# A change to a kernel

A Trainium2 kernel in raw Bass. Each change is traced through the code before it is run; then its result is given, and at the end why.

## The inputs

From the reference program:

~~~python
kernel_name = 'mk_conv_preact_d1_conv_nchw64_r2_bae7de'
_drawn_inputs = setup_inputs
def setup_inputs(seed: int=0):
    np.random.seed(seed)
    _w = jnp.asarray
    def _rec_inputs():
        import jax
        import jax.numpy as jnp
        _gk = jax.random.key(seed)
        x = -9.26e-05 + 0.9999 * jax.random.normal(jax.random.fold_in(_gk, 1), (16, 32, 96, 96), jnp.float32)
        return x
    x = _rec_inputs()
    def _L0_conv_setup():
        import jax, jax.numpy as jnp
        import numpy as np
        NUM_FEAT = 32
        N_EXPERTS = 7
        RES_SCALE = 1.0
        def _conv2d_same(x_nchw, w_oihw, b):
            y = jax.lax.conv_general_dilated(x_nchw, w_oihw, window_strides=(1, 1), padding='SAME', dimension_numbers=('NCHW', 'OIHW', 'NCHW'))
            return y + b[None, :, None, None]
        key = jax.random.key(seed)
        ks = jax.random.split(key, 12)
        B, C, H, W = (16, NUM_FEAT, 96, 96)
        s = 0.05
        inp = {'x': jax.random.normal(ks[0], (B, C, H, W), jnp.float32), 'conv1_w': jax.random.normal(ks[1], (C, C, 3, 3), jnp.float32) * s, 'conv1_b': jax.random.normal(ks[2], (C,), jnp.float32) * s, 'conv2_w': jax.random.normal(ks[3], (C, C, 3, 3), jnp.float32) * s, 'conv2_b': jax.random.normal(ks[4], (C,), jnp.float32) * s, 'experts_w1': jax.random.normal(ks[5], (N_EXPERTS, C, C, 3, 3), jnp.float32) * s, 'experts_b1': jax.random.normal(ks[6], (N_EXPERTS, C), jnp.float32) * s, 'experts_w2': jax.random.normal(ks[7], (N_EXPERTS, C, C, 3, 3), jnp.float32) * s, 'experts_b2': jax.random.normal(ks[8], (N_EXPERTS, C), jnp.float32) * s, 'gate_w': jax.random.normal(ks[9], (N_EXPERTS, C), jnp.float32) * (1.0 / np.sqrt(C)), 'gate_b': jax.random.normal(ks[10], (N_EXPERTS,), jnp.float32) * 0.01}
        return inp
    _L0_conv_all = _L0_conv_setup()
    _L0_conv_in = {k: v for k, v in _L0_conv_all.items() if k in ('conv1_w', 'conv1_b', 'conv2_w', 'conv2_b', 'experts_w1', 'experts_b1', 'experts_w2', 'experts_b2', 'gate_w', 'gate_b')}
    del _L0_conv_all
    return {'x': x, 'L0_conv_conv1_w': _L0_conv_in['conv1_w'], 'L0_conv_conv1_b': _L0_conv_in['conv1_b'], 'L0_conv_conv2_w': _L0_conv_in['conv2_w'], 'L0_conv_conv2_b': _L0_conv_in['conv2_b'], 'L0_conv_experts_w1': _L0_conv_in['experts_w1'], 'L0_conv_experts_b1': _L0_conv_in['experts_b1'], 'L0_conv_experts_w2': _L0_conv_in['experts_w2'], 'L0_conv_experts_b2': _L0_conv_in['experts_b2'], 'L0_conv_gate_w': _L0_conv_in['gate_w'], 'L0_conv_gate_b': _L0_conv_in['gate_b']}
def setup_inputs(seed=0):
    import zlib
    import numpy as np
    out = dict(_drawn_inputs(seed))
    spreads = {}
    factors = {'L0_conv_conv1_b': 3.598,
     'L0_conv_experts_b1': 8.0,
     'L0_conv_experts_b2': 5.905,
     'L0_conv_gate_w': 64.0,
     'L0_conv_gate_b': 36.976}
    for name, (base, spread) in spreads.items():
        noise = np.random.default_rng([zlib.crc32(name.encode()), seed]).standard_normal(out[name].shape)
        drawn = base * np.exp(spread * noise) if base else spread * noise
        out[name] = jnp.asarray(drawn.astype(out[name].dtype))
    for name, factor in factors.items():
        out[name] = (out[name] * factor).astype(out[name].dtype)
    return out
~~~

## The kernel

This version passes the check below. Parts that the changes do not touch are left out, as marked.

~~~python
from contextlib import ExitStack
import concourse.bass as bass
from concourse import mybir
F32 = mybir.dt.float32
F16 = mybir.dt.float16
ALU = mybir.AluOpType
ACT = mybir.ActivationFunctionType
AX_X = mybir.AxisListType.X
P = 128
EPS = 1e-5
WS = 16.0
HS = 0.25
STRAIGHT, CROSSED = 0, 1
HI, LO = 0, 1
PRODUCTS = ((HI, HI), (HI, LO), (LO, HI))
WSETS = 3
RING = 6
# ... lines 18 to 23 stand in the diff
    def plus(self, n):
        return Sample(self.i, self.c + n)
# ... lines 26 to 29 left out
    def parity(self):
# ... lines 31 to 37 left out
    def known(self, value):
        return isinstance(self.i, int) and self.number == value
    def at_least(self, value):
        if not isinstance(self.i, int):
            assert self.c >= value or self.c + (LAPS - 1) * RING < value
        return self.c >= value
def build(nc, x, w1, b1, w2, b2, ew1, eb1, ew2, eb2, gw, gb, out):
    N, C, H, W = x.shape
    E = ew1.shape[0]
    G = P // C
    NB = H // G
    NS = NB + 1
    RP = W + 2
    GRP = 5
    SPG = NS // GRP
    PIX = NB * W
    TAPS = 3 * 2 * C
# ... lines 55 to 57 left out
    SC = PIX // STAT
# ... lines 59 to 61 left out
    with ctx:
        def sb(name, shape, dt=F32):
            return ctx.enter_context(nc.sbuf_tensor(name, shape, dt))
        def sem(name):
            return ctx.enter_context(nc.semaphore(name))
        img = [sb(f"img{i}", [P, NB, W]) for i in range(RING)]
        xh = [sb(f"xh{i}", [P, NB, W]) for i in range(2)]
        a1 = [sb(f"a1_{i}", [P, 2, NB, RP], F16) for i in range(2)]
        c1 = [sb(f"c1_{i}", [P, 2, NS, RP], F16) for i in range(2)]
        a2 = [sb(f"a2_{i}", [P, 2, NS, RP], F16) for i in range(2)]
        c2 = [sb(f"c2_{i}", [P, 2, NB, RP], F16) for i in range(2)]
        hid = [sb(f"hid{i}", [P, SPG, W]) for i in range(2)]
        natural = sb("natural", [P, 2, 2, C * 9])
        padded = sb("padded", [P, 2, 2, 3, 5, C])
        bank = sb("bank", [P, E1, 2, TAPS + 1])
# ... lines 77 to 79 left out
        table = sb("table", [P, 3 * E + 2])
        gbias = sb("gbias", [P, E])
# ... lines 82 to 90 left out
        mv = [sb(f"mv{i}", [P, 2]) for i in range(RING)]
        col = [sb(f"col{i}", [P, 16]) for i in range(RING)]
        logit = [sb(f"logit{i}", [P, E]) for i in range(RING)]
# ... lines 94 to 100 stand in the diff
        pset = ctx.enter_context(nc.psum_tensor("pset", [P, 512], F32))
        x_in = [sem(f"x_in{i}") for i in range(RING)]
        crossed1 = [sem(f"crossed1_{i}") for i in range(RING)]
        crossed1_high = [sem(f"crossed1_high{i}") for i in range(EARLY)]
        crossed2 = sem("crossed2")
        stored = [sem(f"stored{i}") for i in range(RING)]
        x_half = [sem(f"x_half{i}") for i in range(EARLY)]
        w_in = [sem(f"w_in{v}") for v in range(2)]
        s_in = sem("s_in")
        ident_ok = sem("ident_ok")
        table_ok = sem("table_ok")
        pads_ok = sem("pads_ok")
        small_ok = sem("small_ok")
        table_ps = sem("table_ps")
        padded_ok = [sem(f"padded_ok{v}") for v in range(2)]
# ... lines 116 to 122 stand in the diff
        coef_ok = sem("coef_ok")
        xh_ok = sem("xh_ok")
        hi1_ok = sem("hi1_ok")
        lo1_ok = sem("lo1_ok")
        gwp_ok = sem("gwp_ok")
        gate_ps = sem("gate_ps")
        logit_ok = sem("logit_ok")
        expo_ok = sem("expo_ok")
        bias_ok = sem("bias_ok")
        mix_step = sem("mix_step")
        mix_ok = sem("mix_ok")
        whi_ok = sem("whi_ok")
        w_ok = sem("w_ok")
        res_ok = sem("res_ok")
        conv1_ps = sem("conv1_ps")
        hid_ok = sem("hid_ok")
        lo2_ok = sem("lo2_ok")
# ... lines 140 to 143 left out
        class Link:
            def __init__(self, eng, s):
                self.eng, self.sem, self.base, self.n = eng, s, 0, 0
            def __call__(self, ins):
                ins.then_inc(self.sem, 1)
                self.n += 1
                self.eng.wait_ge(self.sem, self.base + self.n)
        def halves(t):
# ... lines 152 to 164 stand in the diff
            t = s.plus(offset)
            if not isinstance(t.i, int):
                assert t.c >= first and t.c + (LAPS - 1) * RING < N
                step(t, *args)
            elif first <= t.number < N:
                step(t, *args)
        def schedule(slot, eng, begin, first, last, link=None, per_slot=0):
# ... lines 172 to 187 left out
        def _(sp):
            xv = x.rearrange("n c (k g) w -> n g c k w", g=G)
            ov = out.rearrange("n c (k g) w -> n g c k w", g=G)
            def load(t):
                if early(t):
                    for arrived, b0 in ((x_half[t.ring], 0), (x_in[t.ring], NB // 2)):
                        for g in range(G):
                            sp.dma_start(img[t.ring][g * C:(g + 1) * C, b0:b0 + NB // 2, :],
                                         xv[t.number, g, :, b0:b0 + NB // 2, :]).then_inc(arrived, 16)
                    return
                if not isinstance(t.i, int) or t.at_least(RING):
                    sp.wait_ge(stored[t.ring], STORE * (t.lap + 1))
# ... lines 200 to 202 left out
            def store(t, half):
# ... lines 204 to 207 left out
                for g0, g1 in pieces:
                    b0, b1 = g0 * SPG, min(g1 * SPG, NB)
                    sp.wait_ge(fin_ok, t.number * GRP + g1)
                    for g in range(G):
                        sp.dma_start(ov[t.number, g, :, b0:b1, :],
                                     img[t.ring][g * C:(g + 1) * C, b0:b1, :]).then_inc(stored[t.ring], 16)
            def cross1(t):
                if early(t):
                    parts = ((hi1_ok, HI, LO, crossed1_high[t.ring]), (lo1_ok, LO, 2, crossed1[t.ring]))
                else:
                    parts = ((lo1_ok, HI, 2, crossed1[t.ring]),)
                for ready, p0, p1, done in parts:
                    sp.wait_ge(ready, t.number + 1)
                    for half, d0 in ((0, 0), (1, 1)):
# ... lines 222 to 235 stand in the diff
                run(cross1, s, 0, 0)
                run(store, s, -2, 0, 0)
                run(store, s, -2, 0, 1)
            schedule(slot, sp, -2, 2, 17)
            for b in range(RING):
                images = len(range(b, N, RING)) + (2 if b == (N - 1) % RING else 1)
                sp.wait_ge(stored[b], STORE * images)
        @block.tensor
        def _(pe):
            pe.wait_ge(ident_ok, 1)
            def transpose_table():
                pe.wait_ge(small_ok, 1)
# ... lines 248 to 254 stand in the diff
                    pe.wait_ge(wt_act if n % 2 == 0 else wt_dve, (n - 4) // 2 + 1)
                for j in range(3):
                    kw, row = divmod(part * 3 + j, 2)
                    last = nc.tensor.transpose(
                        pg[n % 4][:, j * P:(j + 1) * P],
                        padded[:, v, eg, kw, 1 - row:5 - row, :].rearrange("p h c -> p (h c)"),
# ... lines 261 to 266 stand in the diff
                pe.wait_ge(lo1_ok, s.number + 1)
                pe.wait_ge(crossed1[s.ring], 32 * (s.lap + 1))
            def gather_rows(t):
                pe.wait_ge(mv_ok, t.number + 1)
                nc.tensor.matmul(pstat[:, 0:3 * G], same[:, :],
                                 triples[t.parity][:, :, :].rearrange("p g a -> p (g a)"),
# ... lines 273 to 282 stand in the diff
                        for side, (kind, tile, b0, nb, at) in enumerate(sides):
                            last = nc.tensor.matmul(
                                pg[g][side * 64:side * 64 + 64, at:at + nb * W].rearrange("p (b w) -> p b w", w=W),
                                wts[s.c % WSETS][kind][:, v, weight, kw * 64:(kw + 1) * 64],
                                tile[:, image, b0:b0 + nb, kw:kw + W],
# ... lines 288 to 293 stand in the diff
                    if early(s):
                        pe.wait_ge(crossed1_high[s.ring], 32)
                    else:
# ... lines 297 to 312 stand in the diff
                    pe.wait_ge(crossed2, s.number + 1)
                if s.at_least(N - 1):
                    pe.wait_ge(fin_ok, (s.number - 1) * GRP + g + 1)
# ... lines 316 to 381 stand in the diff
                nc.scalar.activation(expo[t.ring][:, :], logit[t.ring][:, :], ACT.Exp,
                                     bias=c[:, NMAX:NMAX + 1],
                                     accum_out=c[:, ESUM:ESUM + 1]).then_inc(expo_ok, 1)
            def weights_high(t):
                act.wait_ge(mix_ok, t.number + 1)
                if t.at_least(WSETS):
# ... lines 388 to 398 stand in the diff
                if not (s.known(0) and g < 2):
                    act.wait_ge(lo2_ok, s.number * GRP + g - 1)
                if g == 0 and s.at_least(2):
# ... lines 402 to 417 stand in the diff
                    act.wait_ge(lo2_ok, (t.number + 1) * GRP)
                    if t.at_least(2):
                        act.wait_ge(conv2_ps, (t.number - 1) * GRP)
                d, a = (halves(k[t.parity])[half].rearrange("p a b w -> p a (b w)").bitcast(F32) for k in (c2, a2))
                first = (1 - half) * RP // 2
# ... lines 423 to 467 stand in the diff
            nc.vector.memset(ones[:, :], 1.0)
            nc.vector.memset(padded[:, :, :, :, 0:5:4, :].rearrange("p v e k h c -> p (v e k) h c"), 0.0)
            def statistics(t):
# ... lines 471 to 475 left out
                for j in range(STAT):
                    if early(t) and j == STAT // 2:
                        dve.wait_ge(x_in[t.ring], LOAD)
                    last = nc.vector.bn_stats(stats[t.ring][:, j, :], flat[:, j * SC:(j + 1) * SC])
                link(last)
            def aggregate(t):
                link(nc.vector.bn_aggr(mv[t.ring][:, :], stats[t.ring][:, :, :].rearrange("p a b -> p (a b)")))
                nc.vector.tensor_scalar(triples[t.parity][:, :, 1], row[:, 0, :], mv[t.ring][:, 0:1], None, ALU.mult)
                nc.vector.tensor_scalar(triples[t.parity][:, :, 2], row[:, 1, :], mv[t.ring][:, 1:2], None,
                                        ALU.mult).then_inc(mv_ok, 1)
            def channel_moments(t):
                c = col[t.ring]
                dve.wait_ge(rows_ps, t.number + 1)
                nc.vector.tensor_copy(c[:, NUMBER:NUMBER + 1], pstat[:, 0:1])
                link(nc.vector.bn_aggr(c[:, MEAN:VAR + 1], pstat[:, 0:3 * G]))
# ... lines 491 to 505 stand in the diff
            def softmax_out(t):
# ... lines 507 to 523 stand in the diff
                    out=mix[:, (e + 1) % 2, :, :], in0=bank[:, e, :, :], scalar=gate[t.ring][:, e:e + 1],
                    in1=bank[:, E, :, :] if e == 0 else mix[:, e % 2, :, :],
                    op0=ALU.mult, op1=ALU.add).then_inc(mix_step if e < E - 1 else mix_ok, 1)
            def biases(t):
                dve.wait_ge(mix_ok, t.number + 1)
# ... lines 529 to 537 stand in the diff
                link(nc.vector.tensor_tensor(st[:, :, LO, :], mix[:, E % 2, :, 0:TAPS], st[:, :, HI, :],
                                             ALU.subtract))
                for a, b in ((0, 1), (1, 0)):
                    last = nc.vector.tensor_copy(halves(cr)[a].rearrange("p v a b -> p (v a b)"),
                                                 halves(st)[b].rearrange("p v a b -> p (v a b)"))
# ... lines 543 to 552 stand in the diff
                if g == 0:
                    dve.wait_ge(res_ok, s.number + 1)
                b0, b1 = g * SPG, min((g + 1) * SPG, NB)
                r = img[s.ring][:, b0:b1, :]
                nc.vector.scalar_tensor_tensor(
                    out=r, in0=pg[g][:, 0:(b1 - b0) * W].rearrange("p (b w) -> p b w", w=W),
                    scalar=1.0 / (WS * HS), in1=r, op0=ALU.mult, op1=ALU.add).then_inc(fin_ok, 1)
# ... lines 560 to 563 left out
            def pad_kernels(v):
                dve.wait_ge(w_in[v], 16 * 3)
                for eg in range(2):
                    last = nc.vector.tensor_copy(padded[:, v, eg, :, 1:4, :],
                                             natural[:, v, eg, :].rearrange("p (c h w) -> p w h c", c=C, h=3))
                last.then_inc(padded_ok[v], 1)
            def row_constants():
                dve.wait_ge(ident_ok, 1)
                link(nc.vector.tensor_reduce(pick[:, :], ident[:, :].rearrange("p (g c) -> p c g", g=G), AX_X, ALU.add))
                for g in range(G):
                    nc.vector.tensor_copy(same[:, g * C:(g + 1) * C], pick[:, :])
                link(nc.vector.tensor_reduce(row[:, 0, :], ident[:, :].rearrange("p (g c) -> p g c", g=G), AX_X, ALU.add))
                link(nc.vector.tensor_scalar(row[:, 1, :], row[:, 0, :], float(PIX), None, ALU.mult))
                for i in range(2):
                    last = nc.vector.tensor_copy(triples[i][:, :, 0], row[:, 1, :])
                link(last)
# ... lines 580 to 694 stand in the diff
            nc.gpsimd.memset(minus_half[:, :], -0.5)
            for b in range(RING):
                nc.gpsimd.memset(free[0:1, b:b + 1], 0.0).then_inc(stored[b], STORE)
            link(nc.gpsimd.memset(small[:, :, :], 0.0))
# ... lines 699 to 705 left out
            nc.gpsimd.dma_start(gbias[:, :], gb.rearrange("(a e) -> a e", a=1).to_broadcast([P, E])).then_inc(s_in, 16)
            for straight, shifted in ((a1, c1), (a2, a2)):
                for i in range(2):
                    link(nc.gpsimd.memset(straight[i][:, :, :, 0:RP:RP - 1], 0.0))
                    last = nc.gpsimd.memset(shifted[i][:, :, 0:NS:NS - 1, :], 0.0)
                last.then_inc(pads_ok, 1)
            def coefficients(t):
                c = col[t.ring]
# ... lines 714 to 746 stand in the diff
    import numpy as _np
# ... lines 748 to 761 left out
~~~

## The check

Each version is built for the chip and then run in the instruction-level simulator with its race detector on. The run must end, and the outputs must be finite and agree with the reference within bounds. A version can fail by a data race, a semaphore race, a deadlock, NaN or inf, wrong values, a read of memory that it has not written, or a refusal by the build. The simulator fills memory that was never written with NaN and refuses most reads of bytes that still belong to an earlier tile. The race detector takes semaphore waits and drains, with what follows from them, as order. Queue order serves between TensorE's matmuls and transposes, except in the row-tile case below; on another engine it does not order a compute instruction's write after an earlier compute instruction's read, whatever the distance. It also counts as data races, when nothing orders them, two engines on one PSUM bank and 32-partition quadrant, reads included; two matmuls from different row tiles of one tiling mode into one bank and quadrant; and two Pool instructions in which different Q7 cores both read or both write the same 16 partitions, the cores being counted from each operand's start partition. A wait on an engine's compute instruction covers its earlier compute instructions. Most reads of SBUF or PSUM bytes last written under another tensor's name are refused, padding included.

## Change 1, to the kernel above

~~~diff
--- before.py
+++ after.py
@@ -18,6 +18,7 @@
 LAPS = 2
 EARLY = 2
 WARM = 7
+PARTS = 4
 class Sample:
     def __init__(self, i, c):
         self.i, self.c = i, c
@@ -94,7 +95,7 @@
         expo = [sb(f"expo{i}", [P, E]) for i in range(RING)]
         gwp = [sb(f"gwp{i}", [P, E]) for i in range(RING)]
         gate = [sb(f"gate{i}", [P, E]) for i in range(RING)]
-        NUMBER, VEPS, NMEAN, RSTD, NBIAS, RS1, RB, B1, POOLED, NMAX, ESUM, RSUM, MEAN, VAR = range(14)
+        NUMBER, VEPS, NMEAN, RSTD, NBIAS, RS1, RB, B1, POOLED, NMAX, ESUM, RSUM, MEAN, VAR, SCALED, B2 = range(16)
         pg = [ctx.enter_context(nc.psum_tensor(f"pg{i}", [P, 512], F32)) for i in range(GRP)]
         pstat = ctx.enter_context(nc.psum_tensor("pstat", [P, 512], F32))
         pgate = ctx.enter_context(nc.psum_tensor("pgate", [P, 512], F32))
@@ -116,7 +117,6 @@
         wt_ps = sem("wt_ps")
         wt_act = sem("wt_act")
         wt_dve = sem("wt_dve")
-        bank_ok = sem("bank_ok")
         mv_ok = sem("mv_ok")
         rows_ps = sem("rows_ps")
         veps_ok = sem("veps_ok")
@@ -152,13 +152,6 @@
             return t[0:P // 2], t[P // 2:P]
         def g_parity(s, g):
             return (s.c * GRP + g) % 2
-        def group_pieces(g):
-            j0, j1 = g * SPG, (g + 1) * SPG
-            if g == 0:
-                return ((P - C, P, 0, 1), (0, P, 1, j1))
-            if g == GRP - 1:
-                return ((0, P, j0, j1 - 1), (0, P - C, j1 - 1, j1))
-            return ((0, P, j0, j1),)
         def early(t):
             return isinstance(t.i, int) and t.number < EARLY
         def run(step, s, offset, first, *args):
@@ -222,14 +215,6 @@
                         sp.dma_start(halves(c1[t.parity])[half][:, p0:p1, d0:d0 + NB, :].rearrange("p a b w -> p a (b w)"),
                                      halves(a1[t.parity])[half][:, p0:p1].rearrange("p a b w -> p a (b w)")
                                      ).then_inc(done, 16)
-            def load_kernels():
-                for v, ew, bw in ((1, ew2, w2), (0, ew1, w1)):
-                    kernels = ew.rearrange("e o c h w -> (e o) (c h w)")
-                    sp.dma_start(natural[:, v, 0, :], kernels[0:P, :]).then_inc(w_in[v], 16)
-                    sp.dma_start(natural[0:(E - 4) * C, v, 1, :], kernels[P:E * C, :]).then_inc(w_in[v], 16)
-                    sp.dma_start(natural[(E - 4) * C:P, v, 1, :],
-                                 bw.rearrange("o c h w -> o (c h w)")).then_inc(w_in[v], 16)
-            load_kernels()
             load(Sample(0, 0))
             def slot(s):
                 run(load, s, 2, 1)
@@ -248,7 +233,7 @@
                 nc.tensor.transpose(pset[:, 0:32], small[:, :, :].rearrange("p g c -> p (g c)"),
                                     ident[0:32, 0:32]).then_inc(table_ps, 1)
             def transpose_kernels(n):
-                v, eg, part = 1 - n // 4, n // 2 % 2, n % 2
+                v, eg, part = n // 4, n // 2 % 2, n % 2
                 if n % 4 == 0:
                     pe.wait_ge(padded_ok[v], 1)
                 if n >= 4:
@@ -261,6 +246,7 @@
                         ident[:, :])
                 last.then_inc(wt_ps, 1)
             def warm_up():
+                pe.wait_ge(whi_ok, 1)
                 for _ in range(WARM):
                     nc.tensor.matmul(pset[:, P:2 * P], ident[:, :], same[:, :], start=True, stop=True)
             def wait_low_part(s):
@@ -273,10 +259,12 @@
                                  start=True, stop=True).then_inc(rows_ps, 1)
             def logits(t):
                 pe.wait_ge(gwp_ok, t.number + 1)
+                if not t.known(0):
+                    pe.wait_ge(logit_ok, t.number)
                 nc.tensor.matmul(pgate[:, 0:E], ones[:, :], gwp[t.ring][:, :],
                                  start=True, stop=True).then_inc(gate_ps, 1)
-            def group(v, s, g, *sides):
-                for image, weight in PRODUCTS:
+            def products(v, s, g, pairs, *sides):
+                for image, weight in pairs:
                     if early(s) and v == 0 and g == 0 and image == LO:
                         wait_low_part(s)
                     for kw in range(3):
@@ -288,6 +276,11 @@
                                 start=(image, weight, kw) == (HI, HI, 0),
                                 stop=(image, weight, kw) == (*PRODUCTS[-1], 2))
                 return last
+            def conv1_sides(s, g):
+                lo = g * SPG
+                skip = 1 if g == 0 else 0
+                return ((STRAIGHT, a1[s.parity], lo - 1 + skip, SPG - skip, skip * W),
+                        (CROSSED, c1[s.parity], lo, SPG, 0))
             def conv1_group(s, g):
                 if g == 0:
                     pe.wait_ge(w_ok, s.number + 1)
@@ -297,16 +290,19 @@
                         wait_low_part(s)
                 if s.at_least(2):
                     pe.wait_ge(fin_ok, (s.number - 2) * GRP + g + 1)
-                elif s.at_least(1):
+                else:
                     pe.wait_ge(hid_ok, g + 1)
-                elif g == 0:
-                    pe.wait_ge(wt_act, 4)
-                    pe.wait_ge(wt_dve, 4)
-                lo = g * SPG
-                skip = 1 if g == 0 else 0
-                group(0, s, g,
-                      (STRAIGHT, a1[s.parity], lo - 1 + skip, SPG - skip, skip * W),
-                      (CROSSED, c1[s.parity], lo, SPG, 0)).then_inc(conv1_ps, 1)
+                products(0, s, g, PRODUCTS, *conv1_sides(s, g)).then_inc(conv1_ps, 1)
+            def first_conv1():
+                s = Sample(0, 0)
+                pe.wait_ge(w_ok, 1)
+                pe.wait_ge(crossed1_high[0], 32)
+                pe.wait_ge(wt_act, 4)
+                pe.wait_ge(wt_dve, 4)
+                for g in range(GRP):
+                    products(0, s, g, PRODUCTS[:2], *conv1_sides(s, g))
+                for g in range(GRP):
+                    products(0, s, g, PRODUCTS[2:], *conv1_sides(s, g)).then_inc(conv1_ps, 1)
             def conv2_group(s, g):
                 if g == 0:
                     pe.wait_ge(lo2_ok, (s.number + 1) * GRP)
@@ -316,66 +312,72 @@
                 else:
                     pe.wait_ge(hid_ok, (s.number + 1) * GRP + g + 1)
                 n = min(SPG, NB - g * SPG)
-                group(1, s, g,
+                products(1, s, g, PRODUCTS,
                       (CROSSED, c2[s.parity], g * SPG, n, 0),
                       (STRAIGHT, a2[s.parity], g * SPG + 1, n, 0)).then_inc(conv2_ps, 1)
-            for n in range(6):
+            for n in range(8):
                 transpose_kernels(n)
             gather_rows(Sample(0, 0))
-            transpose_kernels(6)
             transpose_table()
-            transpose_kernels(7)
             logits(Sample(0, 0))
             gather_rows(Sample(0, 1))
             logits(Sample(0, 1))
             warm_up()
-            conv1_group(Sample(0, 0), 0)
-            conv1_group(Sample(0, 0), 1)
-            conv1_group(Sample(0, 0), 2)
+            first_conv1()
+            conv1_group(Sample(0, 1), 0)
             gather_rows(Sample(0, 2))
-            conv1_group(Sample(0, 0), 3)
-            conv1_group(Sample(0, 0), 4)
-            conv1_group(Sample(0, 1), 0)
+            conv1_group(Sample(0, 1), 1)
+            conv1_group(Sample(0, 1), 2)
+            conv1_group(Sample(0, 1), 3)
             logits(Sample(0, 2))
-            conv1_group(Sample(0, 1), 1)
             def slot(s):
                 run(conv1_group, s, 0, 2, 0)
                 run(conv1_group, s, 0, 2, 1)
-                run(conv1_group, s, 0, 1, 2)
-                run(logits, s, 1, 3)
-                run(conv1_group, s, 0, 1, 3)
+                run(conv1_group, s, 0, 2, 2)
+                run(conv1_group, s, 0, 2, 3)
                 run(gather_rows, s, 2, 3)
                 run(conv1_group, s, 0, 1, 4)
                 run(conv2_group, s, -1, 0, 0)
                 run(conv2_group, s, -1, 0, 1)
+                run(logits, s, 2, 3)
                 run(conv2_group, s, -1, 0, 2)
                 run(conv2_group, s, -1, 0, 3)
                 run(conv2_group, s, -1, 0, 4)
-            schedule(slot, pe, -2, 2, 16)
+            schedule(slot, pe, 1, 2, 16)
         @block.scalar
         def _(act):
+            def load_kernels():
+                for v, ew, bw in ((0, ew1, w1), (1, ew2, w2)):
+                    kernels = ew.rearrange("e o c h w -> (e o) (c h w)")
+                    act.dma_start(natural[:, v, 0, :], kernels[0:P, :]).then_inc(w_in[v], 16)
+                    act.dma_start(natural[0:(E - 4) * C, v, 1, :], kernels[P:E * C, :]).then_inc(w_in[v], 16)
+                    act.dma_start(natural[(E - 4) * C:P, v, 1, :],
+                                  bw.rearrange("o c h w -> o (c h w)")).then_inc(w_in[v], 16)
             def copy_kernels(n):
-                v, eg, part = 1 - n // 4, n // 2 % 2, n % 2
+                v, eg, part = n // 4, n // 2 % 2, n % 2
                 act.wait_ge(wt_ps, n + 1)
-                nc.scalar.copy(bank[:, 4 * eg:4 * eg + 4, v, part * 96:part * 96 + 96]
-                               .rearrange("p e (j o) -> p e j o", j=3),
-                               pg[n % 4][:, 0:3 * P].rearrange("p (j e o) -> p e j o", j=3, e=4)).then_inc(wt_act, 1)
+                nc.scalar.mul(bank[:, 4 * eg:4 * eg + 4, v, part * 96:part * 96 + 96]
+                              .rearrange("p e (j o) -> p e j o", j=3),
+                              pg[n % 4][:, 0:3 * P].rearrange("p (j e o) -> p e j o", j=3, e=4),
+                              WS).then_inc(wt_act, 1)
             def normalise(t):
                 c = col[t.ring]
                 act.wait_ge(coef_ok, t.number + 1)
                 if t.at_least(2):
                     act.wait_ge(lo1_ok, t.number - 1)
                 nc.scalar.activation(xh[t.parity][:, :, :], img[t.ring][:, :, :], ACT.Identity,
-                                     bias=c[:, NBIAS:NBIAS + 1], scale=c[:, RSTD:RSTD + 1],
-                                     accum_out=c[:, POOLED:POOLED + 1]).then_inc(xh_ok, 1)
+                                     bias=c[:, NBIAS:NBIAS + 1], scale=c[:, RSTD:RSTD + 1]).then_inc(xh_ok, 1)
+            def high_rows(t, b0, b1):
+                c = col[t.ring]
+                return nc.scalar.activation(a1[t.parity][:, HI, b0:b1, 1:1 + W], img[t.ring][:, b0:b1, :],
+                                            ACT.Identity, bias=c[:, NBIAS:NBIAS + 1], scale=c[:, RSTD:RSTD + 1])
             def high_part(t):
-                c = col[t.ring]
+                act.wait_ge(coef_ok, t.number + 1)
                 if t.at_least(2):
                     act.wait_ge(conv1_ps, (t.number - 1) * GRP)
                 else:
                     act.wait_ge(pads_ok, 1)
-                nc.scalar.activation(a1[t.parity][:, HI, :, 1:1 + W], img[t.ring][:, :, :], ACT.Identity,
-                                     bias=c[:, NBIAS:NBIAS + 1], scale=c[:, RSTD:RSTD + 1]).then_inc(hi1_ok, 1)
+                high_rows(t, 0, NB).then_inc(hi1_ok, 1)
             def exponentials(t):
                 act.wait_ge(logit_ok, t.number + 1)
                 c = col[t.ring]
@@ -388,11 +390,6 @@
                     act.wait_ge(conv2_ps, (t.number - WSETS + 1) * GRP)
                 nc.scalar.copy(wts[t.c % WSETS][STRAIGHT][:, :, HI, :],
                                mix[:, E % 2, :, 0:TAPS]).then_inc(whi_ok, 1)
-            def residual(t):
-                c = col[t.ring]
-                act.wait_ge(bias_ok, t.number + 1)
-                nc.scalar.activation(img[t.ring][:, :, :], img[t.ring][:, :, :], ACT.Identity,
-                                     bias=c[:, RB:RB + 1], scale=c[:, RS1:RS1 + 1]).then_inc(res_ok, 1)
             def hidden(s, g):
                 c = col[s.ring]
                 act.wait_ge(conv1_ps, s.number * GRP + g + 1)
@@ -402,16 +399,11 @@
                     act.wait_ge(conv2_ps, (s.number - 1) * GRP)
                 elif g == 0:
                     act.wait_ge(pads_ok, 2)
-                pieces = group_pieces(g)
-                dst = ((hid[g_parity(s, g)], None), (a2[s.parity], HI))
-                for tile, part in dst:
-                    for p0, p1, j0, j1 in pieces:
-                        n0 = j0 - g * SPG
-                        n1 = j1 - g * SPG
-                        o = tile[p0:p1, n0:n1, :] if part is None else tile[p0:p1, part, j0:j1, 1:1 + W]
-                        last = nc.scalar.activation(
-                            o, pg[g][p0:p1, n0 * W:n1 * W].rearrange("p (b w) -> p b w", w=W), ACT.Relu,
-                            bias=c[p0:p1, B1:B1 + 1], scale=HS / WS)
+                j0, j1 = g * SPG, (g + 1) * SPG
+                for o in (hid[g_parity(s, g)][:, :, :], a2[s.parity][:, HI, j0:j1, 1:1 + W]):
+                    last = nc.scalar.activation(
+                        o, pg[g][:, 0:SPG * W].rearrange("p (b w) -> p b w", w=W), ACT.Relu,
+                        bias=c[:, B1:B1 + 1], scale=HS / WS)
                 last.then_inc(hid_ok, 1)
             def cross2(t, half):
                 if half == 0:
@@ -423,45 +415,33 @@
                 last = nc.scalar.copy(d, a[:, :, first:first + NB * RP // 2])
                 if half == 1:
                     last.then_inc(crossed2, 1)
-            copy_kernels(0)
-            copy_kernels(2)
-            copy_kernels(4)
-            copy_kernels(6)
+            load_kernels()
+            for n in range(0, 8, 2):
+                copy_kernels(n)
+            act.wait_ge(coef_ok, 1)
+            act.wait_ge(pads_ok, 1)
+            high_rows(Sample(0, 0), 0, NB // 2)
+            exponentials(Sample(0, 0))
+            high_rows(Sample(0, 0), NB // 2, NB).then_inc(hi1_ok, 1)
             normalise(Sample(0, 0))
-            high_part(Sample(0, 0))
-            exponentials(Sample(0, 0))
-            normalise(Sample(0, 1))
             weights_high(Sample(0, 0))
             exponentials(Sample(0, 1))
-            residual(Sample(0, 0))
             high_part(Sample(0, 1))
-            hidden(Sample(0, 0), 0)
-            hidden(Sample(0, 0), 1)
-            hidden(Sample(0, 0), 2)
+            normalise(Sample(0, 1))
             weights_high(Sample(0, 1))
-            hidden(Sample(0, 0), 3)
-            normalise(Sample(0, 2))
-            hidden(Sample(0, 0), 4)
-            hidden(Sample(0, 1), 0)
-            high_part(Sample(0, 2))
-            cross2(Sample(0, 0), 0)
-            cross2(Sample(0, 0), 1)
-            exponentials(Sample(0, 2))
-            hidden(Sample(0, 1), 1)
             def slot(s):
-                run(hidden, s, -1, 1, 2)
-                run(hidden, s, -1, 1, 3)
-                run(normalise, s, 1, 3)
-                run(hidden, s, -1, 1, 4)
-                run(weights_high, s, 0, 2)
-                run(high_part, s, 1, 3)
-                run(residual, s, -1, 1)
-                run(hidden, s, 0, 2, 0)
-                run(hidden, s, 0, 2, 1)
-                run(cross2, s, -1, 1, 0)
-                run(cross2, s, -1, 1, 1)
-                run(exponentials, s, 1, 3)
-            schedule(slot, act, -1, 3, 16)
+                run(hidden, s, 0, 0, 0)
+                run(hidden, s, 0, 0, 1)
+                run(hidden, s, 0, 0, 2)
+                run(hidden, s, 0, 0, 3)
+                run(normalise, s, 2, 2)
+                run(hidden, s, 0, 0, 4)
+                run(weights_high, s, 1, 2)
+                run(high_part, s, 2, 2)
+                run(cross2, s, 0, 0, 0)
+                run(cross2, s, 0, 0, 1)
+                run(exponentials, s, 2, 2)
+            schedule(slot, act, 0, 2, 15)
         @block.vector
         def _(dve):
             link = Link(dve, dve_link)
@@ -491,15 +471,11 @@
                 nc.vector.tensor_scalar(c[:, NMEAN:NMEAN + 1], c[:, MEAN:MEAN + 1], -1.0, None, ALU.mult)
                 nc.vector.tensor_scalar(c[:, VEPS:VEPS + 1], c[:, VAR:VAR + 1], EPS, None,
                                         ALU.add).then_inc(veps_ok, 1)
-            def pooled_times_gate(t):
-                dve.wait_ge(xh_ok, t.number + 1)
-                nc.vector.tensor_scalar(gwp[t.ring][:, :], table[:, 0:E],
-                                        col[t.ring][:, POOLED:POOLED + 1], None, ALU.mult).then_inc(gwp_ok, 1)
             def softmax_in(t):
                 c = col[t.ring]
                 dve.wait_ge(gate_ps, t.number + 1)
                 link(nc.vector.scalar_tensor_tensor(out=logit[t.ring][:, :], in0=pgate[:, 0:E],
-                                                    scalar=1.0 / (H * W), in1=gbias[:, :],
+                                                    scalar=1.0 / G, in1=gbias[:, :],
                                                     op0=ALU.mult, op1=ALU.add))
                 nc.vector.tensor_reduce(c[:, NMAX:NMAX + 1], logit[t.ring][:, :], AX_X, ALU.max,
                                         negate=True).then_inc(logit_ok, 1)
@@ -507,17 +483,12 @@
                 c = col[t.ring]
                 dve.wait_ge(expo_ok, t.number + 1)
                 link(nc.vector.reciprocal(c[:, RSUM:RSUM + 1], c[:, ESUM:ESUM + 1]))
-                link(nc.vector.tensor_scalar(gate[t.ring][:, 0:E], expo[t.ring][:, :], c[:, RSUM:RSUM + 1], WS,
-                                             ALU.mult, ALU.mult))
-            def low_part(t):
-                dve.wait_ge(hi1_ok, t.number + 1)
-                if t.known(EARLY):
-                    dve.wait_ge(lo1_ok, EARLY)
-                nc.vector.tensor_tensor(a1[t.parity][:, LO, :, 1:1 + W], xh[t.parity][:, :, :],
-                                        a1[t.parity][:, HI, :, 1:1 + W], ALU.subtract).then_inc(lo1_ok, 1)
+                link(nc.vector.tensor_scalar(gate[t.ring][:, 0:E], expo[t.ring][:, :], c[:, RSUM:RSUM + 1], None,
+                                             ALU.mult))
             def mixture(t, e):
                 if e == 0 and t.known(0):
-                    dve.wait_ge(bank_ok, 1)
+                    dve.wait_ge(wt_act, 4)
+                    dve.wait_ge(table_ok, 1)
                 if e > 0:
                     dve.wait_ge(mix_step, t.number * (E - 1) + e)
                 nc.vector.scalar_tensor_tensor(
@@ -529,9 +500,7 @@
                 c = col[t.ring]
                 mixed = mix[:, E % 2, :, TAPS:TAPS + 1]
                 nc.vector.tensor_scalar(c[:, B1:B1 + 1], mixed[:, 0, :], HS / WS, None, ALU.mult)
-                nc.vector.scalar_tensor_tensor(out=c[:, RB:RB + 1], in0=mixed[:, 1, :], scalar=1.0 / WS,
-                                               in1=c[:, NBIAS:NBIAS + 1], op0=ALU.mult, op1=ALU.add
-                                               ).then_inc(bias_ok, 1)
+                nc.vector.tensor_scalar(c[:, B2:B2 + 1], mixed[:, 1, :], 1.0 / WS, None, ALU.mult).then_inc(bias_ok, 1)
             def weights(t):
                 dve.wait_ge(whi_ok, t.number + 1)
                 st, cr = wts[t.c % WSETS][STRAIGHT], wts[t.c % WSETS][CROSSED]
@@ -543,10 +512,13 @@
                 last.then_inc(w_ok, 1)
             def hidden_low(s, g):
                 dve.wait_ge(hid_ok, s.number * GRP + g + 1)
-                for p0, p1, j0, j1 in group_pieces(g):
-                    last = nc.vector.tensor_tensor(a2[s.parity][p0:p1, LO, j0:j1, 1:1 + W],
-                                                   hid[g_parity(s, g)][p0:p1, j0 - g * SPG:j1 - g * SPG, :],
-                                                   a2[s.parity][p0:p1, HI, j0:j1, 1:1 + W], ALU.subtract)
+                j0, j1 = g * SPG, (g + 1) * SPG
+                last = nc.vector.tensor_tensor(a2[s.parity][:, LO, j0:j1, 1:1 + W], hid[g_parity(s, g)][:, :, :],
+                                               a2[s.parity][:, HI, j0:j1, 1:1 + W], ALU.subtract)
+                if g == 0:
+                    last = nc.vector.memset(a2[s.parity][P - 2 * C:P - C, :, 0, 1:1 + W], 0.0)
+                elif g == GRP - 1:
+                    last = nc.vector.memset(a2[s.parity][P - C:P, :, NS - 1, 1:1 + W], 0.0)
                 last.then_inc(lo2_ok, 1)
             def finish(s, g):
                 dve.wait_ge(conv2_ps, s.number * GRP + g + 1)
@@ -580,115 +552,84 @@
             def copy_table():
                 dve.wait_ge(table_ps, 1)
                 link(nc.vector.tensor_copy(table[:, :], pset[:, 0:3 * E + 2]))
-                nc.vector.tensor_copy(bank[:, :, :, TAPS:].rearrange("p e v a -> p v (e a)"),
-                                  table[:, E:].rearrange("p (v e) -> p v e", v=2)).then_inc(table_ok, 1)
+                nc.vector.tensor_scalar(bank[:, :, :, TAPS:].rearrange("p e v a -> p v (e a)"),
+                                        table[:, E:].rearrange("p (v e) -> p v e", v=2), WS, None,
+                                        ALU.mult).then_inc(table_ok, 1)
             def copy_kernels(n):
-                v, eg, part = 1 - n // 4, n // 2 % 2, n % 2
+                v, eg, part = n // 4, n // 2 % 2, n % 2
                 dve.wait_ge(wt_ps, n + 1)
-                nc.vector.tensor_copy(bank[:, 4 * eg:4 * eg + 4, v, part * 96:part * 96 + 96]
-                                      .rearrange("p e (j o) -> p e j o", j=3),
-                                      pg[n % 4][:, 0:3 * P].rearrange("p (j e o) -> p e j o", j=3, e=4)).then_inc(wt_dve, 1)
-            pad_kernels(1)
+                ins = nc.vector.tensor_scalar(bank[:, 4 * eg:4 * eg + 4, v, part * 96:part * 96 + 96]
+                                              .rearrange("p e (j o) -> p e j o", j=3),
+                                              pg[n % 4][:, 0:3 * P].rearrange("p (j e o) -> p e j o", j=3, e=4),
+                                              WS, None, ALU.mult)
+                ins.then_inc(wt_dve, 1)
+                if n == 7:
+                    dve.wait_ge(wt_dve, 4)
+            row_constants()
+            pad_kernels(0)
             copy_kernels(1)
             copy_kernels(3)
-            pad_kernels(0)
-            row_constants()
+            pad_kernels(1)
             copy_kernels(5)
+            copy_kernels(7)
             statistics(Sample(0, 0))
             aggregate(Sample(0, 0))
             repeat_table()
             channel_moments(Sample(0, 0))
             copy_table()
-            copy_kernels(7)
             statistics(Sample(0, 1))
-            pooled_times_gate(Sample(0, 0))
+            softmax_in(Sample(0, 0))
             aggregate(Sample(0, 1))
-            softmax_in(Sample(0, 0))
             softmax_out(Sample(0, 0))
             mixture(Sample(0, 0), 0)
+            mixture(Sample(0, 0), 1)
             channel_moments(Sample(0, 1))
-            mixture(Sample(0, 0), 1)
-            mixture(Sample(0, 0), 2)
-            mixture(Sample(0, 0), 3)
-            mixture(Sample(0, 0), 4)
-            mixture(Sample(0, 0), 5)
-            pooled_times_gate(Sample(0, 1))
-            mixture(Sample(0, 0), 6)
+            for e in range(2, E):
+                mixture(Sample(0, 0), e)
+            biases(Sample(0, 0))
             softmax_in(Sample(0, 1))
-            biases(Sample(0, 0))
             weights(Sample(0, 0))
             softmax_out(Sample(0, 1))
-            mixture(Sample(0, 1), 0)
-            mixture(Sample(0, 1), 1)
-            mixture(Sample(0, 1), 2)
+            for e in range(E):
+                mixture(Sample(0, 1), e)
+            biases(Sample(0, 1))
+            weights(Sample(0, 1))
             statistics(Sample(0, 2))
-            mixture(Sample(0, 1), 3)
-            mixture(Sample(0, 1), 4)
             aggregate(Sample(0, 2))
             hidden_low(Sample(0, 0), 0)
-            mixture(Sample(0, 1), 5)
-            mixture(Sample(0, 1), 6)
+            channel_moments(Sample(0, 2))
             hidden_low(Sample(0, 0), 1)
-            channel_moments(Sample(0, 2))
-            biases(Sample(0, 1))
             hidden_low(Sample(0, 0), 2)
-            weights(Sample(0, 1))
             hidden_low(Sample(0, 0), 3)
-            pooled_times_gate(Sample(0, 2))
             hidden_low(Sample(0, 0), 4)
             statistics(Sample(0, 3))
-            hidden_low(Sample(0, 1), 0)
-            aggregate(Sample(0, 3))
             softmax_in(Sample(0, 2))
-            low_part(Sample(0, 2))
-            softmax_out(Sample(0, 2))
-            mixture(Sample(0, 2), 0)
-            channel_moments(Sample(0, 3))
-            hidden_low(Sample(0, 1), 1)
-            finish(Sample(0, 0), 0)
-            mixture(Sample(0, 2), 1)
-            hidden_low(Sample(0, 1), 2)
-            mixture(Sample(0, 2), 2)
-            hidden_low(Sample(0, 1), 3)
-            mixture(Sample(0, 2), 3)
-            mixture(Sample(0, 2), 4)
-            mixture(Sample(0, 2), 5)
-            mixture(Sample(0, 2), 6)
-            biases(Sample(0, 2))
-            finish(Sample(0, 0), 1)
-            weights(Sample(0, 2))
-            hidden_low(Sample(0, 1), 4)
-            finish(Sample(0, 0), 2)
-            finish(Sample(0, 0), 3)
-            pooled_times_gate(Sample(0, 3))
             def slot(s):
+                run(finish, s, -2, 0, 4)
                 run(statistics, s, 2, 4)
-                run(finish, s, -2, 0, 4)
-                run(aggregate, s, 2, 4)
-                run(hidden_low, s, 0, 2, 0)
-                run(low_part, s, 1, 3)
-                run(softmax_in, s, 1, 3)
-                run(softmax_out, s, 1, 3)
-                run(mixture, s, 1, 3, 0)
-                run(channel_moments, s, 2, 4)
-                run(hidden_low, s, 0, 2, 1)
-                run(mixture, s, 1, 3, 1)
-                run(mixture, s, 1, 3, 2)
-                run(mixture, s, 1, 3, 3)
-                run(mixture, s, 1, 3, 4)
-                run(mixture, s, 1, 3, 5)
-                run(hidden_low, s, 0, 2, 2)
-                run(mixture, s, 1, 3, 6)
-                run(biases, s, 1, 3)
-                run(pooled_times_gate, s, 2, 4)
-                run(weights, s, 1, 3)
-                run(finish, s, -1, 1, 0)
-                run(hidden_low, s, 0, 2, 3)
-                run(hidden_low, s, 0, 2, 4)
-                run(finish, s, -1, 1, 1)
-                run(finish, s, -1, 1, 2)
-                run(finish, s, -1, 1, 3)
-            schedule(slot, dve, -2, 2, 17, link, 7)
+                run(hidden_low, s, 0, 0, 0)
+                run(aggregate, s, 2, 2)
+                run(softmax_out, s, 1, 1)
+                run(mixture, s, 1, 1, 0)
+                run(hidden_low, s, 0, 0, 1)
+                run(channel_moments, s, 2, 2)
+                run(mixture, s, 1, 1, 1)
+                run(mixture, s, 1, 1, 2)
+                run(mixture, s, 1, 1, 3)
+                run(hidden_low, s, 0, 0, 2)
+                run(mixture, s, 1, 1, 4)
+                run(mixture, s, 1, 1, 5)
+                run(mixture, s, 1, 1, 6)
+                run(hidden_low, s, 0, 0, 3)
+                run(biases, s, 1, 1)
+                run(weights, s, 1, 1)
+                run(hidden_low, s, 0, 0, 4)
+                run(finish, s, -1, 0, 0)
+                run(finish, s, -1, 0, 1)
+                run(softmax_in, s, 2, 2)
+                run(finish, s, -1, 0, 2)
+                run(finish, s, -1, 0, 3)
+            schedule(slot, dve, 1, 2, 17, link, 7)
         @block.gpsimd
         def _(pool):
             link = Link(pool, pool_link)
@@ -714,33 +655,46 @@
                 pool.wait_ge(veps_ok, t.number + 1)
                 link(nc.gpsimd.tensor_tensor(c[:, RSTD:RSTD + 1], c[:, VEPS:VEPS + 1], minus_half[:, :], ALU.pow))
                 nc.gpsimd.tensor_tensor(c[:, NBIAS:NBIAS + 1], c[:, NMEAN:NMEAN + 1], c[:, RSTD:RSTD + 1],
-                                        ALU.mult)
-                nc.gpsimd.tensor_scalar(c[:, RS1:RS1 + 1], c[:, RSTD:RSTD + 1], 1.0, None,
-                                        ALU.add).then_inc(coef_ok, 1)
-            def scale_shared():
-                pool.wait_ge(wt_act, 4)
-                pool.wait_ge(wt_dve, 4)
-                pool.wait_ge(table_ok, 1)
-                nc.gpsimd.tensor_scalar(bank[:, E, :, :], bank[:, E, :, :], WS, None,
-                                        ALU.mult).then_inc(bank_ok, 1)
-            def low_part(t, b0, b1):
-                if b0 == 0:
-                    pool.wait_ge(hi1_ok, t.number + 1)
-                    if not t.known(0):
-                        pool.wait_ge(lo1_ok, t.number)
-                last = nc.gpsimd.tensor_tensor(a1[t.parity][:, LO, b0:b1, 1:1 + W], xh[t.parity][:, b0:b1, :],
-                                               a1[t.parity][:, HI, b0:b1, 1:1 + W], ALU.subtract)
-                if b1 == NB:
+                                        ALU.mult).then_inc(coef_ok, 1)
+                nc.gpsimd.tensor_scalar(c[:, RS1:RS1 + 1], c[:, RSTD:RSTD + 1], 1.0, None, ALU.add)
+                link(nc.gpsimd.tensor_tensor(c[:, SCALED:SCALED + 1], mv[t.ring][:, 0:1], c[:, RSTD:RSTD + 1],
+                                             ALU.mult))
+                link(nc.gpsimd.tensor_tensor(c[:, POOLED:POOLED + 1], c[:, SCALED:SCALED + 1],
+                                             c[:, NBIAS:NBIAS + 1], ALU.add))
+                if t.known(0):
+                    pool.wait_ge(table_ok, 1)
+                nc.gpsimd.tensor_tensor(gwp[t.ring][:, :], table[:, 0:E],
+                                        c[:, POOLED:POOLED + 1].to_broadcast([P, E]), ALU.mult).then_inc(gwp_ok, 1)
+            def low_part(t, q0, q1):
+                for q in range(q0, q1):
+                    b0, b1 = q * NB // PARTS, (q + 1) * NB // PARTS
+                    if q == 0:
+                        pool.wait_ge(hi1_ok, t.number + 1)
+                        pool.wait_ge(xh_ok, t.number + 1)
+                    last = nc.gpsimd.tensor_tensor(a1[t.parity][:, LO, b0:b1, 1:1 + W], xh[t.parity][:, b0:b1, :],
+                                                   a1[t.parity][:, HI, b0:b1, 1:1 + W], ALU.subtract)
+                if q1 == PARTS:
                     last.then_inc(lo1_ok, 1)
+            def residual_bias(t):
+                c = col[t.ring]
+                pool.wait_ge(bias_ok, t.number + 1)
+                link(nc.gpsimd.tensor_tensor(c[:, RB:RB + 1], c[:, B2:B2 + 1], c[:, NBIAS:NBIAS + 1], ALU.add))
+            def residual(t):
+                c = col[t.ring]
+                for b0, b1 in ((0, NB // 2), (NB // 2, NB)):
+                    last = nc.gpsimd.tensor_scalar(img[t.ring][:, b0:b1, :], img[t.ring][:, b0:b1, :],
+                                                   c[:, RS1:RS1 + 1], c[:, RB:RB + 1], ALU.mult, ALU.add)
+                last.then_inc(res_ok, 1)
             coefficients(Sample(0, 0))
-            scale_shared()
-            low_part(Sample(0, 0), 0, NB // 2)
             coefficients(Sample(0, 1))
-            low_part(Sample(0, 0), NB // 2, NB)
-            low_part(Sample(0, 1), 0, NB)
+            low_part(Sample(0, 0), 0, PARTS)
+            low_part(Sample(0, 1), 0, PARTS)
             def slot(s):
+                run(residual_bias, s, 0, 0)
+                run(low_part, s, 1, 2, 0, PARTS)
                 run(coefficients, s, 2, 2)
-            schedule(slot, pool, 0, 2, N - 3, link, 1)
+                run(residual, s, 0, 0)
+            schedule(slot, pool, 0, 2, 15, link, 4)
 _INS = ["x"] + [f"L0_conv_{n}" for n in ("conv1_w", "conv1_b", "conv2_w", "conv2_b", "experts_w1", "experts_b1",
                                          "experts_w2", "experts_b2", "gate_w", "gate_b")]
 def kernel(**inputs):
~~~

### Trace

1. Hunks in order.
- `PARTS = 4`; `col` gains `SCALED`, `B2` (columns 14, 15 of `[P, 16]`).
- `bank_ok` and `group_pieces` removed.
- `load_kernels` moves from SP to ACT; kernel order becomes v = 0 then 1 on PE, ACT and DVE.
- PE: `warm_up` waits `whi_ok`; `logits` waits `logit_ok`; `first_conv1` added; prologue and slot reordered.
- ACT: `copy_kernels` scales by WS; `accum_out` dropped; `high_rows` added; `residual` leaves; `hidden` writes all partitions.
- DVE: `pooled_times_gate` and `low_part` leave; `mixture` waits `wt_act`, `table_ok`; `biases` writes `B2`; `hidden_low` gains two memsets into `a2`; new order.
- Pool: `coefficients` extended; `scale_shared` removed; `low_part`, `residual_bias`, `residual`; per-slot link count 4.

2. Shapes: C = 32, G = 4, NB = 24, NS = 25, RP = 98, SPG = 5, E = 7. `schedule` and the start of SP's slot are left out.

3. Kernel set-up: does the new order close a cycle? ACT issues six DMAs, `w_in[0]` and `w_in[1]` reach 48 each. DVE `pad_kernels(0)` raises `padded_ok[0]`; PE transposes n = 0..3 into `pg[0..3]`; ACT copies 0, 2 and DVE 1, 3. DVE `pad_kernels(1)` follows; n = 4 waits `wt_act >= 1`, n = 5 `wt_dve >= 1`, n = 6 `wt_act >= 2`, n = 7 `wt_dve >= 2`. Every count is reached before it is needed. `mixture(0,0)` reads `bank` after `wt_act >= 4`, `table_ok >= 1` and DVE's own `dve.wait_ge(wt_dve, 4)`; these replace the three waits of `scale_shared`.

4. Prologue cycle? PE `logits(0)` needs `gwp_ok` 1, from Pool `coefficients(0)`, which needs `veps_ok` 1 and `table_ok`. DVE reaches `channel_moments(0)` and `copy_table` before `softmax_in(0)`, and PE has `gather_rows(0)` and `transpose_table` ahead of `logits(0)`. `gather_rows(1)` needs `aggregate(1)`, which follows `softmax_in(0)` on DVE. `logits(1)` needs `channel_moments(1)`, behind `mixture(0,1)`, which needs only `expo_ok` 1 from ACT. `warm_up` needs `weights_high(0)`, behind `mix_ok` 1. `first_conv1` needs `w_ok` 1; DVE has `softmax_in(1)` ahead of `weights(0)`, and `gate_ps` 2 is already produced. The prologue resolves.

5. `first_conv1` keeps five accumulation groups open, one per bank `pg[g]`; `start` is set only at (HI, HI, 0) of each side, on separate quadrants. `wait_low_part` fires at g = 0, image LO of the second loop, ahead of every LO read. `conv1_group(1, g)` waits `hid_ok >= g + 1`, after `hidden(0, g)` has read the bank.

6. ACT `high_rows(0, 0, 12)` writes `a1[0]` after `coef_ok` 1 and `pads_ok` 1; `hi1_ok` sits on the second half and covers the first. Pool `low_part` waits `hi1_ok` and the new `xh_ok`, needed now that `normalise` follows the high part in ACT's prologue. Overwrite of `a1` LO for t ≥ 2: `hi1_ok` t+1 follows ACT's `conv1_ps >= (t-1)*5`, which follows `crossed1` of t−2. Ordered.

7. Pool `coefficients`: `SCALED` and `POOLED` each carry a link; the `SCALED` link covers the earlier `NBIAS` and `RS1` writes. `gwp` reads `table` after `table_ok`. `mv[t.ring]` is read after `veps_ok`, which follows the linked `bn_aggr`. Its rewrite at t+6 follows DVE `softmax_in(t)`, behind `gate_ps` and `gwp_ok`. Three links plus `residual_bias` give 4, matching `link, 4`. All operands are SBUF starting at partition 0, so Q7 cores stay on their own partitions. Value: `POOLED` is a per-row mean, summed over 128 partitions and scaled by 1/G = PIX/(H·W) = 2304/9216, consistent with the old sum form.

8. Pool `residual(t)` rewrites `img[t.ring]` in place. Do ACT's reads finish first? `low_part(t)` waits `hi1_ok` and `xh_ok` at t+1 and stands earlier on Pool: in the prologue for t = 0, 1, in slot t−1 otherwise. DVE's `bn_stats` reads precede `veps_ok`. `RB` is linked in `residual_bias`, and `B2` arrives through `bias_ok`. `finish` waits `res_ok`. This move is ordered.

9. `B1`: ACT `hidden` reads it after `conv1_ps`, which follows `w_ok`, incremented by a DVE instruction later than `biases(t)` in both prologue and slot. Covered.

10. `hidden(s, 0)` now reads `pg[0][:, 0:480]` on all partitions. The STRAIGHT side has `skip = 1`, so partitions 0..63, columns 0..95 are not written by conv1. Who wrote them? The transposes wrote `pg[0][:, 0:384]` on all partitions, and later conv2 group 0 writes 0:480. The bytes are written under the name `pg0` and finite. ACT therefore puts Relu of stale values into `a2[..][0:64, HI, 0]`, where the pads held zero; the HI part is fp16, and the stale values scaled by 1/64 stay in range. In `cross2`, half 0 has `first = 49` (skips block 0 of partitions 0..63) and half 1 has `first = 0`. conv2's STRAIGHT side starts at block `g * SPG + 1`. So block 0 of partitions 0..63 is never consumed, and the two memsets restore zeros at partitions 64..95 of block 0 and 96..127 of block 24. The values hold.

11. The new memsets and their neighbour on DVE. For g = 0:
`last = nc.vector.tensor_tensor(a2[..][:, LO, j0:j1, 1:1 + W], hid[..], a2[..][:, HI, j0:j1, 1:1 + W], ALU.subtract)`
`last = nc.vector.memset(a2[..][P - 2 * C:P - C, :, 0, 1:1 + W], 0.0)`
With j0 = 0, j1 = 5, the subtract reads HI of block 0 on partitions 0..127 and writes LO of block 0. The memset writes both HI and LO (`:`) of block 0, columns 1..96, partitions 64..95. The HI bytes overlap the subtract's read, the LO bytes its write. Is anything between them? The subtract has no `then_inc`, it is not passed to `link`, and no `wait_ge` or drain stands between the lines; `lo2_ok` goes on the memset alone. The check states that on an engine other than TensorE queue order does not order a compute instruction's write after an earlier compute instruction's read, whatever the distance. The Trainium skill, "VectorE: DVE Perf Modes", also says the per-op pipeline flush is no data-visibility fence. The write-after-read on `a2[0][64:96, HI, 0, 1:97]` is unordered on every schedule. The same holds for g = 4: blocks 20..24 are read, then block 24 on partitions 96..127 is overwritten. First instance: prologue `hidden_low(Sample(0, 0), 0)`.

12. Is that line reached? It needs `hid_ok` 1: ACT slot 0 `hidden(0, 0)` needs `conv1_ps` 1 and `pads_ok` 2. `conv1_ps` 1 needs `lo1_ok` 1 from Pool's `low_part(0)`, behind `coefficients(1)`, and `crossed1[0]` from SP. DVE passes `weights(1)` first, needing ACT `weights_high(1)`, which precedes slot 0. The printed waits are all met.

13. Remaining places. `pgate`: `logits(t)` waits `logit_ok >= t`, after `softmax_in(t-1)` read the bank. `pstat`: `gather_rows(t)` follows `aggregate(t)`, which is behind `channel_moments(t-1)` on DVE. `mix`: `mixture(t+1, 1)` overwrites slot 0, read by `weights(t)`'s linked subtract and by ACT's copy under `whi_ok`; `E % 2 = 1` is the slot actually read, written at e = 0, and the same waits cover it. DVE slot 1 repeats nothing from the prologue: `aggregate(3)`, `softmax_out(2)`, `channel_moments(3)`. Links per slot: 1+1+1+2+1+1 = 7.

14. Weighing. No deadlock shows in the printed waits, the new operands are in legal memories, and the stale PSUM read is of written bytes. The unordered memset after the subtract in `hidden_low` is certain on every schedule and is met in the first sample. The forecast is a data race on `a2`.

Verdict before the run: it fails with a data race (chance of passing: 6 in 100).

### Result

The version failed with a data race.

~~~text
RaceCondition: Single-core race (core 0)
WRITE(a2_0) without proper synchronization with prior op READ(a2_0) which is DVE instruction #91, but this WRITE is only synchronized with DVE instructions through #88.
Prior Instruction I-3398 : DVE TensorTensor wait:S[hid_ok]>=1 out=[dt.float16@a2_0_set+2451:[[4900, 128], [98, 5], [1, 96]]] in=[dt.float32@hid0_set:[[480, 128], [1, 480]], dt.float16@a2_0_set+1:[[4900, 128], [98, 5], [1, 96]]] op=AluOpType.subtract 
Current Instruction I-3399 : DVE Memset out=[dt.float16@a2_0_set+313601:[[4900, 32], [2450, 2], [1, 96]]] mode=Const constant=0  update:S[lo2_ok]++1
~~~

## Trying a fix

Step 11 names this fault: DVE memset I-3399 overwrites HI bytes of `a2_0` that subtract I-3398 (DVE #91) reads, while the memset is synchronized only through #88. A completion wait must stand between them at g = 0 and g = 4; `link` supplies it, raising seven links per slot to nine.

~~~diff
--- before.py
+++ after.py
@@ -516,4 +516,6 @@
                 last = nc.vector.tensor_tensor(a2[s.parity][:, LO, j0:j1, 1:1 + W], hid[g_parity(s, g)][:, :, :],
                                                a2[s.parity][:, HI, j0:j1, 1:1 + W], ALU.subtract)
+                if g == 0 or g == GRP - 1:
+                    link(last)
                 if g == 0:
                     last = nc.vector.memset(a2[s.parity][P - 2 * C:P - C, :, 0, 1:1 + W], 0.0)
@@ -630,5 +632,5 @@
                 run(finish, s, -1, 0, 2)
                 run(finish, s, -1, 0, 3)
-            schedule(slot, dve, 1, 2, 17, link, 7)
+            schedule(slot, dve, 1, 2, 17, link, 9)
         @block.gpsimd
         def _(pool):
~~~

The link makes DVE wait for the subtract before either memset, ordering the HI overwrite after its read and the LO overwrite after its write. `lo2_ok` still rises once per group. The new risk is the link count: each slot runs g = 0 and g = 4 once, so seven becomes nine, but the body of `schedule` is left out. A later race or wrong value hidden behind this first fault is the larger remaining doubt. Chance of passing: 78 in 100.

The patched version passed the check.

The run confirms that no race is left at either memset, and that nine links per slot serve this `schedule`, whose left-out body the forecast admits it leans on; the two hunks were tested only together, and the patched version was not run on a chip. The patch cures the fault with one wait per memset. No other place to mend shows.

## Why change 1 failed

The deciding rule is the check's: outside TensorE, queue order does not order a compute instruction's write after an earlier compute instruction's read. The kernel before the change had no such memset; `group_pieces` left those rim rows untouched.

Harm on a chip is doubtful: by the model in the Trainium skill, "VectorE: DVE Perf Modes", a Vector instruction whose SBUF output starts in another quadrant than the last SBUF output is held until every earlier Vector instruction has finished, and this memset starts at partition 64 while the subtract's output starts at partition 0 (not run).

The trace in hindsight. Step 11 decided it. The result also settles step 12: the line is reached.

Step 13 is loose in "`mixture(t+1, 1)` overwrites slot 0, read by `weights(t)`'s linked subtract": `weights` reads `mix[:, E % 2]`, slot 1, which `mixture(t+1, 0)` overwrites; the step's next clause gives that value.

Steps 7, 12 and 13 rested on left-out lines: `schedule` and its handling of the link counts. The pass of the patched version bears out their reading, with the DVE count raised by the two new links. Step 4 leaves out a wait in "which needs only `expo_ok` 1 from ACT": `mixture(0,0)`, ahead of `mixture(0,1)`, also waits for `wt_act` 4. ACT's four kernel copies raise it before `exponentials(0)`, so no cycle follows. Step 2 is wrong to call the start of SP's slot left out: the diff prints it, `def slot(s):` and `run(load, s, 2, 1)`. The g = 4 instance of step 11 was not reported, since the failing run stopped at the first race; the patched version orders both.

To carry over. When a change adds a write on an engine other than TensorE to bytes that an earlier instruction of the same engine reads or writes, check that a wait or a drain that covers the earlier instruction stands before the write. The wait may be on that instruction's own increment or on one that follows from its completion, such as that of a later compute instruction of the engine. An increment on the later write alone serves those that wait on it, and does not order the pair.
